# Start-up reordering of the sync queue's loads and stores, the first batch's adapter-factor rounding slots, and the GpSimd split of the shared weight

A Trainium2 kernel in raw Bass, reviewed for correctness before it was run.

## The reference

~~~python
import numpy as np
import jax
import jax.numpy as jnp
def _softmax(x, axis=-1):
    return jax.nn.softmax(x, axis=axis)
def _gelu(x):
    return jax.nn.gelu(x, approximate=True)
def _silu(x):
    return jax.nn.silu(x)
def _sigmoid(x):
    return jax.nn.sigmoid(x)
def _layernorm(x, axis=-1, eps=1e-05):
    m = jnp.mean(x, axis=axis, keepdims=True)
    v = jnp.var(x, axis=axis, keepdims=True)
    return (x - m) / jnp.sqrt(v + eps)
def _scatter_add(tgt, idx, src, axis=0):
    return tgt.at[idx].add(src)
def _segment_sum(src, seg, n):
    return jax.ops.segment_sum(src, seg, n)
kernel_name = 'mk_cond_resid_d4_seqx_r4_4a759b'
def setup_inputs(seed: int=0):
    np.random.seed(seed)
    _w = jnp.asarray
    def _rec_inputs():
        import jax
        import jax.numpy as jnp
        _rk = jax.random.key(seed)
        x = -7.109e-05 + 0.9999 * jax.random.normal(jax.random.fold_in(_rk, 1), (8, 256, 1024), jnp.float32)
        _lenS = 256 - jax.random.randint(jax.random.fold_in(_rk, 7), (8,), 0, max(1, 256 // 4) + 1, jnp.int32)
        _lenS2 = 256 - jax.random.randint(jax.random.fold_in(_rk, 8), (8,), 0, max(1, 256 // 4) + 1, jnp.int32)
        condB_thresholds = jax.random.uniform(jax.random.fold_in(_rk, 11), (8,), jnp.float32, 0.0, 1.82799)
        condB_deltas = jax.random.uniform(jax.random.fold_in(_rk, 12), (8,), jnp.float32, 0.0, 0.0232459)
        condB_zeropoints = jax.random.uniform(jax.random.fold_in(_rk, 13), (8,), jnp.float32, 0.0, 243)
        itok_B_3_7 = jax.random.randint(jax.random.fold_in(_rk, 14), (8,), 3, 8, jnp.int32)
        itok_B_0_2 = jax.random.randint(jax.random.fold_in(_rk, 15), (8,), 0, 3, jnp.int32)
        return (x, condB_thresholds, condB_deltas, condB_zeropoints, itok_B_3_7, itok_B_0_2)
    x, condB_thresholds, condB_deltas, condB_zeropoints, itok_B_3_7, itok_B_0_2 = _rec_inputs()
    def _L0_cond_setup():
        import jax, jax.numpy as jnp
        import numpy as np
        N_LEVELS = 64
        key = jax.random.key(seed)
        k1, k2, k3, k4 = jax.random.split(key, 4)
        x = jax.random.normal(k1, (4, 1024, 1024), dtype=jnp.float32)
        G = 4
        thresholds = jnp.sort(jax.random.uniform(k2, (G,), minval=0.2, maxval=3.0))[::-1].astype(jnp.float32)
        deltas = (jax.random.uniform(k3, (G,)) * 0.02 + 0.005).astype(jnp.float32)
        zero_points = jnp.round(jax.random.uniform(k4, (G,)) * (N_LEVELS - 1)).astype(jnp.float32)
        return {'x': x, 'thresholds': thresholds, 'deltas': deltas, 'zero_points': zero_points}
    _L0_cond_all = _L0_cond_setup()
    _L0_cond_in = {k: v for k, v in _L0_cond_all.items() if k in ()}
    del _L0_cond_all
    def _L1_cond_setup():
        import jax, jax.numpy as jnp
        import numpy as np
        MAX_LORAS, OUT, IN = (8, 1024, 1024)
        B, S = (4, 512)
        key = jax.random.key(seed)
        k1, k2, k3 = jax.random.split(key, 3)
        x = jax.random.normal(k1, (B, S, IN), dtype=jnp.float32)
        weight = jax.random.normal(k2, (MAX_LORAS, OUT, IN), dtype=jnp.float32) * 0.02
        adapter_ids = jax.random.randint(k3, (B,), 0, MAX_LORAS, dtype=jnp.int32)
        return {'x': x, 'weight': weight, 'adapter_ids': adapter_ids}
    _L1_cond_all = _L1_cond_setup()
    _L1_cond_in = {k: v for k, v in _L1_cond_all.items() if k in ('weight',)}
    del _L1_cond_all
    def _L2_cond_setup():
        import jax, jax.numpy as jnp
        import numpy as np
        B, S, D_IN, D_OUT = (4, 512, 1024, 1024)
        R, NUM_LABELERS = (32, 5)
        LORA_SCALING = 16 / 32
        key = jax.random.key(seed)
        k1, k2, k3, k4, k5 = jax.random.split(key, 5)
        x = jax.random.normal(k1, (B, S, D_IN), dtype=jnp.float32)
        labeler_index = jax.random.randint(k2, (B,), 0, NUM_LABELERS, dtype=jnp.int64)
        W = jax.random.normal(k3, (D_OUT, D_IN), dtype=jnp.float32) * 0.02
        lora_A = jax.random.normal(k4, (NUM_LABELERS, D_IN, R), dtype=jnp.float32) * 0.02
        lora_B_w = jax.random.normal(k5, (D_OUT, R), dtype=jnp.float32) * 0.02
        return {'x': x, 'labeler_index': labeler_index, 'W': W, 'lora_A': lora_A, 'lora_B_w': lora_B_w}
    _L2_cond_all = _L2_cond_setup()
    _L2_cond_in = {k: v for k, v in _L2_cond_all.items() if k in ('W', 'lora_A', 'lora_B_w')}
    del _L2_cond_all
    def _L3_cond_setup():
        import jax, jax.numpy as jnp
        import numpy as np
        RANK = 16
        ALPHA = 16.0
        SCALING = ALPHA / RANK
        N_ADAPTERS = 8
        IN_F = 1024
        OUT_F = 1024
        BATCH = 4
        SEQ = 512
        key = jax.random.key(seed)
        kx, ka, kb, ki = jax.random.split(key, 4)
        x = jax.random.normal(kx, (BATCH, SEQ, IN_F), dtype=jnp.float32)
        A = jax.random.normal(ka, (N_ADAPTERS, OUT_F, RANK), dtype=jnp.float32) * 0.02
        B = jax.random.normal(kb, (N_ADAPTERS, RANK, IN_F), dtype=jnp.float32) * 0.02
        adapter_ids = jax.random.randint(ki, (BATCH,), 0, N_ADAPTERS, dtype=jnp.int32)
        return {'x': x, 'A': A, 'B': B, 'adapter_ids': adapter_ids}
    _L3_cond_all = _L3_cond_setup()
    _L3_cond_in = {k: v for k, v in _L3_cond_all.items() if k in ('A', 'B')}
    del _L3_cond_all
    return {'x': x, 'condB_thresholds': condB_thresholds, 'condB_deltas': condB_deltas, 'condB_zeropoints': condB_zeropoints, 'itok_B_3_7': itok_B_3_7, 'itok_B_0_2': itok_B_0_2, 'L1_cond_weight': _L1_cond_in['weight'], 'L2_cond_W': _L2_cond_in['W'], 'L2_cond_lora_A': _L2_cond_in['lora_A'], 'L2_cond_lora_B_w': _L2_cond_in['lora_B_w'], 'L3_cond_A': _L3_cond_in['A'], 'L3_cond_B': _L3_cond_in['B']}
def reference(x, condB_thresholds, condB_deltas, condB_zeropoints, itok_B_3_7, itok_B_0_2, L1_cond_weight, L2_cond_W, L2_cond_lora_A, L2_cond_lora_B_w, L3_cond_A, L3_cond_B):
    import jax
    import jax.numpy as jnp
    def _L0_cond_ref(x, thresholds, deltas, zero_points):
        import jax, jax.numpy as jnp
        import numpy as np
        N_LEVELS = 64
        G = thresholds.shape[0]
        gi = jnp.sum(jnp.abs(x)[..., None] <= thresholds, axis=-1)
        idx = jnp.minimum(gi, G - 1)
        d = deltas[idx]
        zp = zero_points[idx]
        x_quant = jnp.clip(jnp.round(x / d) + zp, 0, N_LEVELS - 1)
        x_dequant = (x_quant - zp) * d
        return jnp.where(gi == G, jnp.float32(0), x_dequant)
    def _L1_cond_ref(x, weight, adapter_ids):
        import jax, jax.numpy as jnp
        import numpy as np
        MAX_LORAS, OUT, IN = (8, 1024, 1024)
        B, S = (4, 512)
        w = weight[adapter_ids]
        return jnp.einsum('bsi,boi->bso', x, w)
    def _L2_cond_ref(x, labeler_index, W, lora_A, lora_B_w):
        import jax, jax.numpy as jnp
        import numpy as np
        B, S, D_IN, D_OUT = (4, 512, 1024, 1024)
        R, NUM_LABELERS = (32, 5)
        LORA_SCALING = 16 / 32
        base = jnp.einsum('bsi,oi->bso', x, W)
        labelers_A = lora_A[labeler_index]
        low = jnp.einsum('bsi,bir->bsr', x, labelers_A)
        delta = jnp.einsum('bsr,or->bso', low, lora_B_w) * LORA_SCALING
        return base + delta
    def _L3_cond_ref(x, A, B, adapter_ids):
        import jax, jax.numpy as jnp
        import numpy as np
        RANK = 16
        ALPHA = 16.0
        SCALING = ALPHA / RANK
        N_ADAPTERS = 8
        IN_F = 1024
        OUT_F = 1024
        BATCH = 4
        SEQ = 512
        B_sel = B[adapter_ids]
        A_sel = A[adapter_ids]
        Bx = jnp.einsum('bni,bri->bnr', x, B_sel)
        out = jnp.einsum('bnr,bor->bno', Bx, A_sel)
        return out * SCALING
    x = x + _L0_cond_ref(x, condB_thresholds, condB_deltas, condB_zeropoints)
    x = x + _L1_cond_ref(x, L1_cond_weight, itok_B_3_7)
    x = x + _L2_cond_ref(x, itok_B_0_2, L2_cond_W, L2_cond_lora_A, L2_cond_lora_B_w)
    x = x + _L3_cond_ref(x, L3_cond_A, L3_cond_B, itok_B_3_7)
    return x
_drawn_inputs = setup_inputs
def setup_inputs(seed=0):
    import zlib
    import numpy as np
    out = dict(_drawn_inputs(seed))
    spreads = {}
    factors = {}
    for name, (base, spread) in spreads.items():
        noise = np.random.default_rng([zlib.crc32(name.encode()), seed]).standard_normal(out[name].shape)
        drawn = base * np.exp(spread * noise) if base else spread * noise
        out[name] = jnp.asarray(drawn.astype(out[name].dtype))
    for name, factor in factors.items():
        out[name] = (out[name] * factor).astype(out[name].dtype)
    return out
~~~

## The kernel before

This version passed the check below.

~~~python
import concourse.bass as bass
from concourse import mybir
from contextlib import ExitStack
def quantised_residual_adapter_stack(nc, x, params, w1, w2t, w2n, b3t, b2n, b2r, a3, la, ids_b, ids_a,
                                     own_rows, low_scale, ident, out, e_dram, g_dram):
    f32, f32r, bf16, i16 = mybir.dt.float32, mybir.dt.float32r, mybir.dt.bfloat16, mybir.dt.int16
    ALU = mybir.AluOpType
    ACT = mybir.ActivationFunctionType
    P = 128
    B, _, KT, T = x.shape
    OT = KT
    G = params.shape[2]
    NA = w1.shape[0]
    NL = la.shape[0]
    R2 = b2n.shape[2]
    R3 = a3.shape[0] // NA
    R = R2 + R3
    D = KT * P
    HALF = KT // 2
    CH = HALF * T
    TOP_LEVEL = 63.0
    MAGIC = 1.5 * 2.0 ** 23
    PAIRS = OT // 2
    OUT_BANKS = 2
    STEPS = 2 * G
    MASKS = STEPS - 2
    DUP = 64
    EH = NA * R2 // P
    LAST = B - 1
    TQ, MK = 4, 2
    ctx = ExitStack()
    with ctx:
        def sb(name, shape, dt=f32):
            return ctx.enter_context(nc.sbuf_tensor(name, shape, dt))
        def pb(name):
            return ctx.enter_context(nc.psum_tensor(name, [P, 512], f32))
        def sem(name):
            return ctx.enter_context(nc.semaphore(name))
        def chunk(t, c):
            return t[:, c * HALF:(c + 1) * HALF, :].rearrange("p k t -> p (k t)")
        xin = sb("xin", [P, KT, T])
        x1 = sb("x1", [P, KT, T])
        x2 = sb("x2", [P, 2, 2 * T])
        x2h = sb("x2h", [P, KT, T], f32r)
        x2l = sb("x2l", [P, KT, T], f32r)
        outb = sb("outb", [P, PAIRS, 2 * T])
        w1b = sb("w1b", [P, OT, KT * P])
        w2h = sb("w2h", [P, OT, KT * P], f32r)
        w2l = sb("w2l", [P, OT, KT * P], f32r)
        stage = sb("stage", [P, 2, KT * P])
        absx = sb("absx", [P, CH])
        tq = sb("tq", [P, TQ, CH])
        uq = sb("uq", [P, 2, CH])
        mask = sb("mask", [P, MK, CH], bf16)
        y = sb("y", [P, CH])
        par = sb("par", [P, 3, G])
        top = sb("top", [P, 8])
        negtop = sb("negtop", [P, 8])
        rdelta = sb("rdelta", [P, G])
        ylow = sb("ylow", [P, G])
        yhigh = sb("yhigh", [P, G])
        magic = sb("magic", [P, 1])
        top_spare = sb("top_spare", [P, 2])
        lscale = sb("lscale", [P, 1])
        ua = sb("ua", [P, D])
        uhh = sb("uhh", [P, D], f32r)
        ul0 = sb("ul0", [P, D], f32r)
        va = sb("va", [P, KT, R2])
        vg = sb("vg", [P, KT, R3])
        vh = sb("vh", [P, KT, P], f32r)
        vl = sb("vl", [P, KT, P], f32r)
        lowh = sb("lowh", [P, T], f32r)
        lows = sb("lows", [P, T], f32r)
        ycut = uq[:, 1, :]
        b3s = chunk(x1, 1).rearrange("p (k r) -> p k r", k=KT)
        a3s = outb[:, 0:2, :].rearrange("p j t -> p (j t)")
        b2s = outb[:, 2, 0:KT * R2].rearrange("p (k r) -> p k r", k=KT)
        rows = outb[:, 2, KT * R2:KT * R2 + NA]
        eye = outb[:, 3, 0:P]
        gsb = ua[:, :].rearrange("p (a k r) -> p a k r", a=NA, k=KT)
        b2rep = stage[:, 1, :]
        w2g = w1b
        dmask = va[:, :, :].rearrange("p k r -> p (k r)").rearrange("p (a r) -> p a r", a=NA)
        e_place = [x2[:, 0, :], x2[:, 1, :], outb[:, 0, :], outb[:, 1, :]]
        x2_bank = [pb(f"x2_bank{i}") for i in range(PAIRS)]
        out_bank = [pb(f"out_bank{i}") for i in range(OUT_BANKS)]
        low_bank = pb("low_bank")
        de_bank = pb("de_bank")
        e_bank = [x2_bank[PAIRS - 2], x2_bank[PAIRS - 1], low_bank, de_bank]
        par_in = sem("par_in")
        x_in = [sem(f"x_in{c}") for c in range(2)]
        w1_in = [sem(f"w1_in{j}") for j in range(OT // 2)]
        ua_zero = sem("ua_zero")
        b_in = sem("b_in")
        small_in = sem("small_in")
        w2g_in = [sem(f"w2g_in{j}") for j in range(KT // 2)]
        stage_in = [sem(f"stage_in{c}") for c in range(2)]
        u_in = sem("u_in")
        v_in = sem("v_in")
        store_done = [sem(f"store_done{c}") for c in range(2)]
        pads = sem("pads")
        par_step = sem("par_step")
        negtop_ready = sem("negtop_ready")
        abs_ready = sem("abs_ready")
        t_ready = sem("t_ready")
        mask_ready = sem("mask_ready")
        u_ready = sem("u_ready")
        clamped = sem("clamped")
        y_ready = sem("y_ready")
        y_cut = sem("y_cut")
        x1_ready = sem("x1_ready")
        pair_done = sem("pair_done")
        x2_ready = sem("x2_ready")
        out_ready = sem("out_ready")
        e_out = sem("e_out")
        diag_ready = sem("diag_ready")
        x2h_ready = sem("x2h_ready")
        x2l_ready = sem("x2l_ready")
        vh_ready = sem("vh_ready")
        vl_ready = sem("vl_ready")
        uh_ready = sem("uh_ready")
        ul_ready = sem("ul_ready")
        low_done = sem("low_done")
        lowh_ready = sem("lowh_ready")
        lows_ready = sem("lows_ready")
        d_done = sem("d_done")
        dmask_ready = sem("dmask_ready")
        g_tiles = sem("g_tiles")
        g_ready = sem("g_ready")
        e_done = sem("e_done")
        e_ready = sem("e_ready")
        w2h_ready = sem("w2h_ready")
        w2l_ready = sem("w2l_ready")
        block = ctx.enter_context(nc.Block())
        def group_of(s):
            return G - 1 - s % G
        def selections(b, s):
            return MASKS * b + s - s // G
        def x2_pairs(n):
            return PAIRS + n
        def out_pairs(n):
            return OUT_BANKS + n
        @block.sync
        def _(sp):
            def load_x(b, c):
                cut = slice(c * HALF, (c + 1) * HALF)
                sp.dma_start(xin[:, cut, :], x[bass.ds(b, 1), :, cut, :].rearrange("b p k t -> (b p) k t")) \
                    .then_inc(x_in[c], 16)
            def load_w1(a, j):
                sp.dma_start(w1b[:, 2 * j:2 * j + 2, :],
                             w1[bass.ds(a, 1), :, 2 * j:2 * j + 2, :].rearrange("a p j n -> (a p) j n")) \
                    .then_inc(w1_in[j], 16)
            def load_u(a):
                for r in (0, DUP):
                    sp.dma_start(ua[r:r + R2, :], e_dram[bass.ds(a, 1)].rearrange("a r n -> (a r) n")) \
                        .then_inc(u_in, 16)
                    sp.dma_start(ua[r + R2:r + R, :], a3[bass.ds(a * R3, R3), :]).then_inc(u_in, 16)
            def load_v(a, lab):
                sp.dma_start(va[:, :, :], la[bass.ds(lab, 1)].rearrange("a p k r -> (a p) k r")) \
                    .then_inc(v_in, 16)
                sp.dma_start(vg[:, :, :], g_dram[bass.ds(a, 1)].rearrange("a p k r -> (a p) k r")) \
                    .then_inc(v_in, 16)
            def ids_of(b):
                a = sp.value_load(ids_a[0:1, bass.ds(b, 1)], min_val=0, max_val=NA - 1)
                lab = sp.value_load(ids_b[0:1, bass.ds(b, 1)], min_val=0, max_val=NL - 1)
                return a, lab
            def store(b, c):
                sp.dma_start(out[bass.ds(b, 1), :, 2 * c:2 * c + 2, :].rearrange("b p j t -> (b p) j t"),
                             outb[:, 2 * c:2 * c + 2, :]).then_inc(store_done[c], 16)
            def load_w2g(i):
                sp.dma_start(w2g[:, i:i + 2, :], w2n[i:i + 2].rearrange("i p n -> p i n")).then_inc(w2g_in[i // 2], 16)
            sp.dma_start(par[:, :, :], params[:, :, :]).then_inc(par_in, 16)
            load_x(0, 0)
            for dst, src in ((b3s, b3t), (b2s, b2n), (eye, ident), (rows, own_rows)):
                sp.dma_start(dst, src).then_inc(b_in, 16)
            load_x(0, 1)
            load_w2g(0)
            for dst, src in ((lscale[:, :], low_scale), (a3s, a3), (b2rep, b2r)):
                sp.dma_start(dst, src).then_inc(small_in, 16)
            for i in range(2, KT, 2):
                load_w2g(i)
            a0, lab0 = ids_of(0)
            def store_e(e, done):
                h, n = divmod(e, 2)
                sp.wait_ge(e_ready, e + 1)
                sp.dma_start(e_dram.rearrange("(h a) r n -> h (a r) n", h=EH)[h, :, n * 512:(n + 1) * 512],
                             e_place[e]).then_inc(done, 16)
            def load_w2(i):
                sp.dma_start(stage[:, i % 2, :], w2t[i, :, :]).then_inc(stage_in[i % 2], 16)
            load_w2(0)
            for j in range(PAIRS):
                sp.wait_ge(g_tiles, 2 * (j + 1))
                load_w1(a0, j)
            sp.wait_ge(e_done, 2 * EH)
            load_w2(1)
            sp.wait_ge(x1_ready, 1)
            load_x(1, 0)
            sp.wait_ge(g_ready, 2)
            sp.dma_start(g_dram.rearrange("a p k r -> p a k r"), gsb[:, :, :, :]).then_inc(store_done[0], 16)
            for e in range(2 * EH - 1):
                store_e(e, e_out)
            store_e(2 * EH - 1, store_done[1])
            for i in range(2, OT):
                sp.wait_ge(w2l_ready, i - 1)
                load_w2(i)
                if i == 2:
                    sp.wait_ge(store_done[0], 16)
                    sp.wait_ge(store_done[1], 16)
                    sp.wait_ge(e_out, 16 * (2 * EH - 1))
                    load_v(a0, lab0)
                    sp.wait_ge(ua_zero, 1)
                    load_u(a0)
            sp.wait_ge(x1_ready, 2)
            load_x(1, 1)
            def next_batch(b, ahead):
                a, lab = ids_of(b + 1)
                for j in range(PAIRS):
                    sp.wait_ge(pair_done, 2 * PAIRS * b + j + 1)
                    load_w1(a, j)
                if ahead:
                    sp.wait_ge(x1_ready, 2 * (b + 1) + 1)
                    load_x(b + 2, 0)
                sp.wait_ge(vl_ready, 4 * (b + 1))
                sp.wait_ge(ul_ready, b + 1)
                load_v(a, lab)
                load_u(a)
                for c in range(2):
                    sp.wait_ge(out_ready, out_pairs(PAIRS * b + 2 * c + 2))
                    store(b, c)
                if ahead:
                    sp.wait_ge(x1_ready, 2 * (b + 1) + 2)
                    load_x(b + 2, 1)
            with sp.Fori(0, LAST - 1) as b:
                next_batch(b, True)
            next_batch(LAST - 1, False)
            for c in range(2):
                sp.wait_ge(out_ready, out_pairs(PAIRS * LAST + 2 * c + 2))
                store(LAST, c)
            for c in range(2):
                sp.wait_ge(store_done[c], 16 * (B + 1))
        @block.gpsimd
        def _(pool):
            nc.gpsimd.memset(vh[:, :, :].bitcast(f32), 0.0).then_inc(pads, 1)
            nc.gpsimd.memset(vl[:, :, :].bitcast(f32), 0.0).then_inc(pads, 1)
            nc.gpsimd.memset(ul0[:, :].bitcast(f32), 0.0).then_inc(pads, 1)
            pool.wait_ge(b_in, 64)
            for o in range(OT):
                pool.wait_ge(stage_in[o % 2], 16 * (o // 2 + 1))
                diag = stage[:, o % 2, o * P:(o + 1) * P]
                nc.gpsimd.tensor_tensor(diag, diag, eye, ALU.add).then_inc(diag_ready, 1)
                pool.wait_ge(diag_ready, o + 1)
                nc.gpsimd.tensor_copy(w2h[:, o, :], stage[:, o % 2, :]).then_inc(w2h_ready, 1)
                pool.wait_ge(w2h_ready, o + 1)
                nc.gpsimd.tensor_tensor(w2l[:, o, :], stage[:, o % 2, :], w2h[:, o, :].bitcast(f32),
                                        ALU.subtract).then_inc(w2l_ready, 1)
                if o == 0:
                    pool.wait_ge(store_done[0], 16)
                    nc.gpsimd.memset(ua[:, :], 0.0).then_inc(ua_zero, 1)
        D_AT, G_AT, E_AT = 6, (7, 11), (11, 12, 13, 13)
        FIRST, SECOND, LATER = range(3)
        ACT_V, DVE_V = (None, 2, 2), (2, 3, 3)
        ACT_U, DVE_U = (None, 4, 4), (8, 5, 5)
        ACT_X2, DVE_X2 = ((5, 6, 7, 8), (6, 7, 8, 9), (8, 9, 10, 11)), ((4, 5, 6, 7), (5, 6, 7, 8), (7, 8, 9, 10))
        ACT_LOW, DVE_LOW = (9, 10, 12), (9, 10, 12)
        ACT_OUT = ((11, 12, STEPS + 3, STEPS + 5), (12, 13, STEPS + 3, STEPS + 5), (14, 15, STEPS + 3, STEPS + 5))
        @block.scalar
        def _(act):
            def multiple(b, s, first=False):
                c, g = s // G, group_of(s)
                if s % G == 0:
                    act.wait_ge(x_in[c], 16 * (b + 1))
                if not (first and s < TQ):
                    act.wait_ge(clamped, STEPS * b + s - TQ + 1)
                nc.scalar.activation(tq[:, s % TQ, :], chunk(xin, c), ACT.Identity, bias=magic[:, 0:1],
                                     scale=rdelta[:, g:g + 1]).then_inc(t_ready, 1)
            def exceeds(b, s, first=False):
                c, g = s // G, group_of(s)
                if s % G == 1:
                    if not (first and c == 0):
                        act.wait_ge(y_cut, 2 * b + c)
                    nc.scalar.activation(absx[:, :], chunk(xin, c), ACT.Abs).then_inc(abs_ready, 1)
                    act.wait_ge(abs_ready, 2 * b + c + 1)
                if s % G:
                    if first and s == 1:
                        act.wait_ge(negtop_ready, 1)
                    if not (first and s <= MK):
                        act.wait_ge(y_ready, selections(b, s - MK))
                    nc.scalar.activation(mask[:, s % MK, :], absx[:, :], ACT.Relu,
                                         bias=negtop[:, g:g + 1], scale=1.0).then_inc(mask_ready, 1)
            def quantiser(b, s, first=False):
                multiple(b, s, first)
                if s >= 2:
                    exceeds(b, s - 2, first)
                elif not first:
                    exceeds(b - 1, s - 2 + STEPS)
            def round_x2(b, j):
                act.wait_ge(x2_ready, x2_pairs(PAIRS * b + j + 1))
                nc.scalar.activation(x2h[:, 2 * j:2 * j + 2, :].rearrange("p k t -> p (k t)"),
                                     x2[:, j % 2, :], ACT.Copy).then_inc(x2h_ready, 1)
            def round_v(b, first):
                act.wait_ge(v_in, 32 * (b + 1))
                if not first:
                    act.wait_ge(low_done, b)
                for c in (0, DUP):
                    nc.scalar.activation(vh[:, :, c:c + R2], va[:, :, :], ACT.Copy).then_inc(vh_ready, 1)
                    nc.scalar.activation(vh[:, :, c + R2:c + R], vg[:, :, :], ACT.Copy).then_inc(vh_ready, 1)
            def round_u(b, first):
                act.wait_ge(u_in, 64 * (b + 1))
                if not first:
                    act.wait_ge(pair_done, 2 * PAIRS * b)
                nc.scalar.activation(uhh[:, :], ua[:, :], ACT.Copy).then_inc(uh_ready, 1)
            def round_low(b):
                act.wait_ge(low_done, b + 1)
                nc.scalar.activation(lowh[:, :], low_bank[:, 0:T], ACT.Copy, scale=lscale[:, 0:1]) \
                    .then_inc(lowh_ready, 1)
                nc.scalar.activation(lows[0:DUP, :], low_bank[0:DUP, 0:T], ACT.Copy,
                                     scale=lscale[0:DUP, 0:1]).then_inc(lowh_ready, 1)
            def finish_out(b, j):
                if j % 2 == 0:
                    act.wait_ge(store_done[j // 2], 16 * (b + 1))
                act.wait_ge(pair_done, 2 * PAIRS * b + PAIRS + j + 1)
                nc.scalar.activation(outb[:, j, :], out_bank[j % OUT_BANKS][:, :], ACT.Copy) \
                    .then_inc(out_ready, 1)
            def adapters_part(s):
                if s == D_AT:
                    act.wait_ge(b_in, 64)
                    act.wait_ge(d_done, 1)
                    for a in range(NA):
                        nc.scalar.activation(dmask[:, a, :], de_bank[:, 0:R2], ACT.Copy,
                                             scale=rows[:, a:a + 1]).then_inc(dmask_ready, 1)
                for h in range(2):
                    if s == G_AT[h]:
                        act.wait_ge(g_tiles, HALF * (h + 1))
                        nc.scalar.activation(gsb[:, :, h * HALF:(h + 1) * HALF, :],
                                             out_bank[h][:, :].rearrange("p (i a r) -> p a i r", i=HALF, a=NA),
                                             ACT.Copy).then_inc(g_ready, 1)
                for e in range(2 * EH):
                    if s == E_AT[e]:
                        act.wait_ge(e_done, e + 1 if e < 2 else 2 * EH)
                        nc.scalar.activation(e_place[e], e_bank[e][:, :], ACT.Copy).then_inc(e_ready, 1)
            act.wait_ge(par_step, 1)
            nc.scalar.activation(negtop[:, :], top[:, :], ACT.Copy, scale=-1.0).then_inc(negtop_ready, 1)
            act.wait_ge(par_step, 6)
            for s in range(STEPS):
                quantiser(0, s, True)
                adapters_part(s)
            quantiser(1, 0)
            act.wait_ge(pads, 4)
            round_v(0, True)
            quantiser(1, 1)
            round_u(0, True)
            def batch(b, slots, kind=LATER, before=LATER):
                for s in range(2, STEPS + 2):
                    if s < 2 + slots:
                        quantiser(b + 1 + s // STEPS, s % STEPS)
                    elif slots:
                        exceeds(b + 1, s - 2)
                    if s == ACT_V[kind]:
                        round_v(b, False)
                    if s == ACT_U[kind]:
                        round_u(b, False)
                    for j in range(PAIRS):
                        if s == ACT_X2[kind][j]:
                            round_x2(b, j)
                    if s == ACT_LOW[kind]:
                        round_low(b)
                    for j in range(PAIRS):
                        if s == ACT_OUT[kind][j]:
                            finish_out(b, j)
                        elif kind != FIRST and s == ACT_OUT[before][j] - STEPS:
                            finish_out(b - 1, j)
            batch(0, STEPS, FIRST)
            batch(1, STEPS, SECOND, FIRST)
            with act.Fori(2, LAST - 1) as b:
                batch(b, STEPS)
            batch(LAST - 1, STEPS - 2)
            batch(LAST, 0)
            for j in range(PAIRS):
                if ACT_OUT[LATER][j] >= STEPS + 2:
                    finish_out(LAST, j)
        @block.vector
        def _(dve):
            def value(b, s):
                g = group_of(s)
                dve.wait_ge(t_ready, STEPS * b + s + 1)
                nc.vector.tensor_scalar(tq[:, s % TQ, :], tq[:, s % TQ, :], -MAGIC, par[:, 1, g:g + 1],
                                        ALU.add, ALU.mult).then_inc(u_ready, 1)
            def clamp(b, s, first=False):
                g = group_of(s)
                dve.wait_ge(u_ready, STEPS * b + s + 1)
                if s % G == 1 and not (first and s == 1):
                    dve.wait_ge(x1_ready, 2 * b + s // G)
                clamped_y = uq[:, s % 2, :] if s % G else y[:, :]
                nc.vector.tensor_scalar(clamped_y, tq[:, s % TQ, :], ylow[:, g:g + 1], yhigh[:, g:g + 1],
                                        ALU.max, ALU.min).then_inc(clamped, 1)
            def await_selection(b, s, first=False):
                if s % G:
                    dve.wait_ge(clamped, STEPS * b + s + 1)
                    dve.wait_ge(mask_ready, selections(b, s))
                    if not (first and s == 1):
                        dve.wait_ge(y_ready, selections(b, s - 1))
            def select(s):
                if s % G:
                    nc.vector.copy_predicated(y[:, :], mask[:, s % MK, :].bitcast(i16), uq[:, s % 2, :]) \
                        .then_inc(y_ready, 1)
            def cut_y(b, c):
                dve.wait_ge(y_ready, selections(b, G * (c + 1) - 1))
                nc.vector.scalar_tensor_tensor(ycut, absx[:, :], top[:, G - 1:G], y[:, :],
                                               ALU.is_gt, ALU.mult).then_inc(y_cut, 1)
            def add_y(b, c):
                dve.wait_ge(y_cut, 2 * b + c + 1)
                nc.vector.tensor_tensor(chunk(x1, c), chunk(xin, c), ycut, ALU.add).then_inc(x1_ready, 1)
            def quantiser(b, s, first=False, meanwhile=None):
                def back(n):
                    return (b, s - n) if s >= n else None if first else (b - 1, s - n + STEPS)
                to_clamp, to_select = back(1), back(2)
                ends_chunk = s % G == 1 and to_select is not None
                if ends_chunk and not meanwhile:
                    await_selection(*to_select, first)
                value(b, s)
                if ends_chunk and meanwhile:
                    await_selection(*to_select, first)
                    meanwhile()
                if to_select and not ends_chunk:
                    await_selection(*to_select, first)
                if to_clamp and not ends_chunk:
                    clamp(*to_clamp, first)
                    if meanwhile:
                        meanwhile()
                if to_select:
                    select(to_select[1])
                if ends_chunk:
                    chunk_before = (to_select[0], to_select[1] // G)
                    cut_y(*chunk_before)
                    dve.wait_ge(y_cut, 2 * chunk_before[0] + chunk_before[1] + 1)
                    clamp(*to_clamp)
                    add_y(*chunk_before)
            def flush(b):
                await_selection(b, STEPS - 2)
                clamp(b, STEPS - 1)
                select(STEPS - 2)
                await_selection(b, STEPS - 1)
                select(STEPS - 1)
                cut_y(b, 1)
                add_y(b, 1)
            def finish_x2(b, j):
                dve.wait_ge(pair_done, 2 * PAIRS * b + j + 1)
                if j >= 2:
                    dve.wait_ge(x2l_ready, PAIRS * b + j - 1)
                nc.vector.tensor_tensor(x2[:, j % 2, :], x2_bank[j][:, :],
                                        x1[:, 2 * j:2 * j + 2, :].rearrange("p k t -> p (k t)"), ALU.add) \
                    .then_inc(x2_ready, 1)
            def split_x2(b, j):
                dve.wait_ge(x2h_ready, PAIRS * b + j + 1)
                pair = slice(2 * j, 2 * j + 2)
                nc.vector.tensor_tensor(x2l[:, pair, :].rearrange("p k t -> p (k t)"), x2[:, j % 2, :],
                                        x2h[:, pair, :].rearrange("p k t -> p (k t)").bitcast(f32),
                                        ALU.subtract).then_inc(x2l_ready, 1)
            def split_v(b):
                dve.wait_ge(vh_ready, 4 * (b + 1))
                for c in (0, DUP):
                    for src, lo, hi in ((va, c, c + R2), (vg, c + R2, c + R)):
                        nc.vector.tensor_tensor(vl[:, :, lo:hi], src[:, :, :], vh[:, :, lo:hi].bitcast(f32),
                                                ALU.subtract).then_inc(vl_ready, 1)
            def split_u(b):
                dve.wait_ge(uh_ready, b + 1)
                nc.vector.tensor_tensor(ul0[0:DUP, :], ua[0:DUP, :], uhh[0:DUP, :].bitcast(f32),
                                        ALU.subtract).then_inc(ul_ready, 1)
            def split_low(b):
                dve.wait_ge(lowh_ready, 2 * (b + 1))
                nc.vector.scalar_tensor_tensor(lows[DUP:P, :], low_bank[DUP:P, 0:T], lscale[DUP:P, 0:1],
                                               lowh[DUP:P, :].bitcast(f32), ALU.mult, ALU.subtract) \
                    .then_inc(lows_ready, 1)
            nc.vector.memset(magic[:, :], MAGIC).then_inc(pads, 1)
            dve.wait_ge(par_in, 16)
            nc.vector.max(top[:, :], par[:, 0, :]).then_inc(par_step, 1)
            nc.vector.reciprocal(rdelta[:, :], par[:, 1, :]).then_inc(par_step, 1)
            nc.vector.tensor_scalar(ylow[:, :], par[:, 2, :], -1.0, None, ALU.mult).then_inc(par_step, 1)
            nc.vector.tensor_scalar(yhigh[:, :], par[:, 2, :], -1.0, TOP_LEVEL, ALU.mult, ALU.add) \
                .then_inc(par_step, 1)
            dve.wait_ge(par_step, 4)
            nc.vector.tensor_tensor(ylow[:, :], ylow[:, :], par[:, 1, :], ALU.mult).then_inc(par_step, 1)
            nc.vector.tensor_tensor(yhigh[:, :], yhigh[:, :], par[:, 1, :], ALU.mult).then_inc(par_step, 1)
            nc.vector.memset(top_spare[:, 0:1], 0.0).then_inc(x2_ready, PAIRS)
            nc.vector.memset(top_spare[:, 1:2], 0.0).then_inc(out_ready, OUT_BANKS)
            dve.wait_ge(par_step, 6)
            for s in range(STEPS):
                quantiser(0, s, True)
            quantiser(1, 0)
            def batch(b, steps, kind=LATER):
                for s in range(1, STEPS + 1):
                    if s == DVE_V[kind]:
                        split_v(b)
                    if s == DVE_U[kind]:
                        split_u(b)
                    if s == DVE_LOW[kind]:
                        split_low(b)
                    for j in range(PAIRS):
                        if s == DVE_X2[kind][j]:
                            finish_x2(b, j)
                    split = (lambda: split_x2(b, DVE_X2[kind].index(s))) if s in DVE_X2[kind] else None
                    if s < 1 + steps:
                        quantiser(b + 1 + s // STEPS, s % STEPS, meanwhile=split)
                    elif split:
                        split()
            batch(0, STEPS, FIRST)
            batch(1, STEPS, SECOND)
            with dve.Fori(2, LAST - 1) as b:
                batch(b, STEPS)
            batch(LAST - 1, STEPS - 1)
            flush(LAST)
            batch(LAST, 0)
        @block.tensor
        def _(pe):
            pe.wait_ge(b_in, 64)
            for k in range(KT):
                last = nc.tensor.matmul(de_bank[:, 0:R2], b3s[:, k, :], b2s[:, k, :],
                                        start=(k == 0), stop=(k == KT - 1))
            last.then_inc(d_done, 1)
            def adapters_e(e):
                per = P // R2
                h, n = divmod(e, 2)
                half = slice(n * 512, (n + 1) * 512)
                nc.tensor.matmul(e_bank[e][:, :], eye, b2rep[:, half], start=True, stop=False)
                nc.tensor.matmul(e_bank[e][:, :], dmask[:, h * per:(h + 1) * per, :].rearrange("p a r -> p (a r)"),
                                 a3s[:, half], start=False, stop=True).then_inc(e_done, 1)
            for i in range(KT):
                if i % 2 == 0:
                    pe.wait_ge(w2g_in[i // 2], 16)
                into = out_bank[i // HALF][:, (i % HALF) * P:(i % HALF + 1) * P]
                nc.tensor.matmul(into, eye, b3s[:, i, :], start=True, stop=False)
                for o in range(OT):
                    last = nc.tensor.matmul(into, w2g[:, i, o * P:(o + 1) * P], b3s[:, o, :],
                                            start=False, stop=(o == OT - 1))
                last.then_inc(g_tiles, 1)
            pe.wait_ge(dmask_ready, NA)
            pe.wait_ge(small_in, 48)
            for e in range(2 * EH):
                adapters_e(e)
            def product(b, o, tiles):
                into = out_bank[o // 2 % OUT_BANKS][:, (o % 2) * T:(o % 2 + 1) * T]
                for k in tiles:
                    cut = slice(k * P, (k + 1) * P)
                    for i, (w, xs) in enumerate(((w2h, x2h), (w2l, x2h), (w2h, x2l))):
                        nc.tensor.matmul(into, w[:, o, cut], xs[:, k, :], start=(o % 2 == 0 and k == 0 and i == 0),
                                         stop=False, skip_group_check=True)
            def v_x2(tiles):
                for k in tiles:
                    for i, (v, xs) in enumerate(((vh, x2h), (vl, x2h), (vh, x2l))):
                        last = nc.tensor.matmul(low_bank[:, 0:T], v[:, k, :], xs[:, k, :],
                                                start=(k == 0 and i == 0), stop=(k == KT - 1 and i == 2),
                                                skip_group_check=True)
                return last
            def u_low(j):
                for q in (2 * j, 2 * j + 1):
                    into = out_bank[j % OUT_BANKS][:, (q % 2) * T:(q % 2 + 1) * T]
                    cut = slice(q * P, (q + 1) * P)
                    nc.tensor.matmul(into, uhh[:, cut], lows[:, :], start=False, stop=False, skip_group_check=True)
                    last = nc.tensor.matmul(into, ul0[:, cut], lows[:, :], start=False, stop=True,
                                            skip_group_check=True)
                last.then_inc(pair_done, 1)
            def batch(b, w2_comes=False):
                for c in range(2):
                    pe.wait_ge(x1_ready, 2 * b + c + 1)
                    for o in range(OT):
                        j = o // 2
                        if c == 0 and o % 2 == 0:
                            pe.wait_ge(w1_in[j], 16 * (b + 1))
                            pe.wait_ge(x2_ready, PAIRS * b + j + 1)
                            if w2_comes and j >= PAIRS - 2:
                                pe.wait_ge(e_ready, j - (PAIRS - 2) + 1)
                        for k in range(c * HALF, (c + 1) * HALF):
                            last = nc.tensor.matmul(x2_bank[j][:, (o % 2) * T:(o % 2 + 1) * T],
                                                    w1b[:, o, k * P:(k + 1) * P], x1[:, k, :],
                                                    start=(o % 2 == 0 and k == 0), stop=(k == KT - 1),
                                                    skip_group_check=True)
                        if c == 1 and o % 2 == 1:
                            last.then_inc(pair_done, 1)
                early, late = range(KT - 2), range(KT - 2, KT)
                pe.wait_ge(vl_ready, 4 * (b + 1))
                pe.wait_ge(x2l_ready, PAIRS * (b + 1) - 1)
                v_x2(early)
                pe.wait_ge(out_ready, PAIRS * b + 1)
                for o in range(2):
                    if w2_comes:
                        pe.wait_ge(w2l_ready, o + 1)
                    product(b, o, early)
                pe.wait_ge(x2l_ready, PAIRS * (b + 1))
                v_x2(late).then_inc(low_done, 1)
                for o in range(OT):
                    if o % 2 == 0 and o:
                        pe.wait_ge(out_ready, PAIRS * b + o // 2 + 1)
                    if w2_comes and o >= 2:
                        pe.wait_ge(w2l_ready, o + 1)
                    product(b, o, range(KT) if o >= 2 else late)
                    if o == 2:
                        pe.wait_ge(lows_ready, b + 1)
                        pe.wait_ge(ul_ready, b + 1)
                        u_low(0)
                    elif o % 2 == 1 and o > 1:
                        u_low(o // 2)
            pe.wait_ge(g_ready, 2)
            batch(0, True)
            with pe.Fori(1, B) as b:
                batch(b)
def kernel(**inputs):
    import numpy as np
    import concourse.bacc as bacc
    from concourse.bass_utils import run_bass_kernel_spmd
    P = 128
    x = np.asarray(inputs["x"])
    B, T, D = x.shape
    KT = D // P
    w1 = np.asarray(inputs["L1_cond_weight"])
    w2 = np.asarray(inputs["L2_cond_W"])
    la = np.asarray(inputs["L2_cond_lora_A"])
    b2 = np.asarray(inputs["L2_cond_lora_B_w"])
    a3 = np.asarray(inputs["L3_cond_A"])
    b3 = np.asarray(inputs["L3_cond_B"])
    NA, NL, R2, R3 = w1.shape[0], la.shape[0], la.shape[2], a3.shape[2]
    params = np.stack([np.asarray(inputs[n]) for n in
                       ("condB_thresholds", "condB_deltas", "condB_zeropoints")])
    row = np.arange(P)
    arrays = {
        "x": x.reshape(B, T, KT, P).transpose(0, 3, 2, 1),
        "params": np.broadcast_to(params, (P,) + params.shape),
        "w1": w1.reshape(NA, KT, P, KT, P).transpose(0, 4, 1, 3, 2).reshape(NA, P, KT, D),
        "w2t": w2.reshape(KT, P, KT, P).transpose(0, 3, 2, 1).reshape(KT, P, D),
        "w2n": w2.reshape(KT, P, KT, P).transpose(2, 1, 0, 3).reshape(KT, P, D),
        "b3t": b3.reshape(NA * R3, KT, P).transpose(2, 1, 0),
        "b2n": b2.reshape(KT, P, R2).transpose(1, 0, 2),
        "b2r": np.tile(b2.T, (P // R2, 1)),
        "a3": a3.transpose(0, 2, 1).reshape(NA * R3, D),
        "la": la.reshape(NL, KT, P, R2).transpose(0, 2, 1, 3),
        "ids_b": np.asarray(inputs["itok_B_0_2"]).reshape(1, B),
        "ids_a": np.asarray(inputs["itok_B_3_7"]).reshape(1, B),
        "own_rows": (row[:, None] // R3 == np.arange(NA)).astype(np.float32),
        "ident": np.eye(P, dtype=np.float32),
        "low_scale": np.where(row % 64 < R2, 0.5, 1.0).astype(np.float32)[:, None],
    }
    arrays = {n: np.ascontiguousarray(a) for n, a in arrays.items()}
    nc = bacc.Bacc("TRN2", target_bir_lowering=False, num_devices=1)
    args = {n: nc.dram_tensor(n, a.shape, mybir.dt.from_np(a.dtype), kind="ExternalInput").ap()
            for n, a in arrays.items()}
    args["out"] = nc.dram_tensor("out", (B, P, KT // 2, 2 * T), mybir.dt.float32, kind="ExternalOutput").ap()
    args["e_dram"] = nc.dram_tensor("e_dram", (NA, R2, D), mybir.dt.float32, kind="Internal").ap()
    args["g_dram"] = nc.dram_tensor("g_dram", (NA, P, KT, R3), mybir.dt.float32, kind="Internal").ap()
    quantised_residual_adapter_stack(nc, **args)
    r = run_bass_kernel_spmd(nc, [arrays], core_ids=[0])
    got = np.asarray(r.results[0]["out"]).reshape(B, P, KT, T)
    return np.ascontiguousarray(got.transpose(0, 3, 2, 1).reshape(B, T, D))
~~~

## The change

The change shortens the ramp into the first batch. The sync queue stores G and fetches the next batch's first x chunk before it waits for the E products. It fetches the second x chunk halfway through the shared-weight loads instead of after them. ScalarE no longer rounds the first adapter factors between quantiser steps ahead of batch 0; it does so in that batch's own slots, as later batches do, with VectorE's `split_v` one step later. GpSimd forms the high part of the shared weight with a multiply by 1.0 instead of a copy.

~~~diff
--- before.py
+++ after.py
@@ -190,18 +190,21 @@
             load_w2(0)
             for j in range(PAIRS):
                 sp.wait_ge(g_tiles, 2 * (j + 1))
                 load_w1(a0, j)
+            sp.wait_ge(g_ready, 2)
+            sp.dma_start(g_dram.rearrange("a p k r -> p a k r"), gsb[:, :, :, :]).then_inc(store_done[0], 16)
+            sp.wait_ge(x1_ready, 1)
+            load_x(1, 0)
             sp.wait_ge(e_done, 2 * EH)
             load_w2(1)
-            sp.wait_ge(x1_ready, 1)
-            load_x(1, 0)
-            sp.wait_ge(g_ready, 2)
-            sp.dma_start(g_dram.rearrange("a p k r -> p a k r"), gsb[:, :, :, :]).then_inc(store_done[0], 16)
             for e in range(2 * EH - 1):
                 store_e(e, e_out)
             store_e(2 * EH - 1, store_done[1])
             for i in range(2, OT):
+                if i == OT // 2:
+                    sp.wait_ge(x1_ready, 2)
+                    load_x(1, 1)
                 sp.wait_ge(w2l_ready, i - 1)
                 load_w2(i)
                 if i == 2:
                     sp.wait_ge(store_done[0], 16)
@@ -209,10 +212,8 @@
                     sp.wait_ge(e_out, 16 * (2 * EH - 1))
                     load_v(a0, lab0)
                     sp.wait_ge(ua_zero, 1)
                     load_u(a0)
-            sp.wait_ge(x1_ready, 2)
-            load_x(1, 1)
             def next_batch(b, ahead):
                 a, lab = ids_of(b + 1)
                 for j in range(PAIRS):
                     sp.wait_ge(pair_done, 2 * PAIRS * b + j + 1)
@@ -248,19 +249,20 @@
                 pool.wait_ge(stage_in[o % 2], 16 * (o // 2 + 1))
                 diag = stage[:, o % 2, o * P:(o + 1) * P]
                 nc.gpsimd.tensor_tensor(diag, diag, eye, ALU.add).then_inc(diag_ready, 1)
                 pool.wait_ge(diag_ready, o + 1)
-                nc.gpsimd.tensor_copy(w2h[:, o, :], stage[:, o % 2, :]).then_inc(w2h_ready, 1)
+                nc.gpsimd.tensor_scalar(w2h[:, o, :], stage[:, o % 2, :], 1.0, None, ALU.mult) \
+                    .then_inc(w2h_ready, 1)
                 pool.wait_ge(w2h_ready, o + 1)
                 nc.gpsimd.tensor_tensor(w2l[:, o, :], stage[:, o % 2, :], w2h[:, o, :].bitcast(f32),
                                         ALU.subtract).then_inc(w2l_ready, 1)
                 if o == 0:
                     pool.wait_ge(store_done[0], 16)
                     nc.gpsimd.memset(ua[:, :], 0.0).then_inc(ua_zero, 1)
         D_AT, G_AT, E_AT = 6, (7, 11), (11, 12, 13, 13)
         FIRST, SECOND, LATER = range(3)
-        ACT_V, DVE_V = (None, 2, 2), (2, 3, 3)
-        ACT_U, DVE_U = (None, 4, 4), (8, 5, 5)
+        ACT_V, DVE_V = (2, 2, 2), (3, 3, 3)
+        ACT_U, DVE_U = (4, 4, 4), (8, 5, 5)
         ACT_X2, DVE_X2 = ((5, 6, 7, 8), (6, 7, 8, 9), (8, 9, 10, 11)), ((4, 5, 6, 7), (5, 6, 7, 8), (7, 8, 9, 10))
         ACT_LOW, DVE_LOW = (9, 10, 12), (9, 10, 12)
         ACT_OUT = ((11, 12, STEPS + 3, STEPS + 5), (12, 13, STEPS + 3, STEPS + 5), (14, 15, STEPS + 3, STEPS + 5))
         @block.scalar
@@ -344,22 +346,20 @@
             for s in range(STEPS):
                 quantiser(0, s, True)
                 adapters_part(s)
             quantiser(1, 0)
+            quantiser(1, 1)
             act.wait_ge(pads, 4)
-            round_v(0, True)
-            quantiser(1, 1)
-            round_u(0, True)
             def batch(b, slots, kind=LATER, before=LATER):
                 for s in range(2, STEPS + 2):
                     if s < 2 + slots:
                         quantiser(b + 1 + s // STEPS, s % STEPS)
                     elif slots:
                         exceeds(b + 1, s - 2)
                     if s == ACT_V[kind]:
-                        round_v(b, False)
+                        round_v(b, kind == FIRST)
                     if s == ACT_U[kind]:
-                        round_u(b, False)
+                        round_u(b, kind == FIRST)
                     for j in range(PAIRS):
                         if s == ACT_X2[kind][j]:
                             round_x2(b, j)
                     if s == ACT_LOW[kind]:
~~~

## The check

The check is the build for the chip, then a run in the instruction-level simulator with its race detector on. The run must end, and the outputs must be finite and agree with the reference within bounds. The ways it can end:

A. it passes
B. a data race: two accesses to the same memory (SBUF, PSUM or DRAM) that nothing orders, a PSUM bank conflict among them
C. a semaphore race: a wait that different increments can meet, or an increment or clear that is not ordered with a wait and can change what the wait sees
D. deadlock or hang: instructions wait on each other for ever, whether the build finds the cycle, the simulator stops, or the run times out
E. NaN or inf turns up in an output or on the way
F. wrong values: finite, but they differ from the reference by more than the check allows
G. a read of memory that was never written or still holds another tile's data, or an access out of bounds
H. the build refuses the kernel: no space, an operand or instruction that the hardware rules do not allow, or a check of the builder such as low-precision accumulation
I. the chip stops the program with an error

## The review, before the run

Constants: STEPS=16, G=8, PAIRS=4, EH=2, OT=8, B=8.

**Deadlock, the greatest risk, since blocking waits moved on three queues.**
- SP now waits `g_ready, 2`, then `x1_ready, 1`, then `e_done, 4`. ScalarE raises g_ready at s=7 and s=11 from g_tiles 4 and 8, which need only w2g, b3s and eye, all issued earlier. VectorE raises x1_ready to 1 at step 9 of batch 0, using only batch 0's x. PE's E products need dmask and `small_in, 48`. None of these needs `load_w2(1)` or an E store, so the order is sound.
- GpSimd stops after o=0 on `store_done[0], 16`. The G store feeding it now comes earlier. Its o=1 needs `load_w2(1)`, which still follows.
- At i=4 SP waits `x1_ready, 2`. VectorE produces it in `quantiser(1, 1)`, which needs t_ready 18 and the mask of (0,15). ScalarE now emits both in `quantiser(1, 1)` directly after `quantiser(1, 0)`, which needs only `load_x(1, 0)`. VectorE reaches it at s=1, before `split_v` at s=3. The factor loads are already issued at i=2.
- ScalarE blocks at s=2 on v_in 32 and at s=4 on u_in 64. SP meets both at i=2, after w2l_ready 1, store_done, e_out 48 and ua_zero. None depends on ScalarE past its prologue.
- VectorE s=3 needs vh_ready 4 from ScalarE s=2, where `multiple(1,2)` wants clamped 15, already reached. VectorE s=4 needs t_ready 21 and the mask of (1,2), both issued before `round_u`. `split_x2(0,0)` needs `round_x2` at ScalarE s=5, which needs clamped 18 and y_ready 15, from VectorE s=2 and s=3. No cycle.

**Aliased buffers.**
- x2 slots 0 and 1 hold E pieces until their DMAs finish. VectorE first overwrites x2 at s=4. Its `split_v` at s=3 has waited on vh_ready, hence on v_in, which SP issues only after `e_out, 48`. Had DVE_V moved past 4 this link would be lost; at 3 it holds.
- outb slots 0 and 1 (a3s, then E) are rewritten at ScalarE s=11 and s=12, after its v_in wait, so both E stores have finished.
- stage slot 1 (b2rep) is reloaded only after `e_done, 2 * EH`. va (dmask) is reloaded later still.
- ua: G store, store_done[0], memset, ua_zero, load_u. Unchanged.
- xin halves are refilled only after x1_ready 1 and 2, behind VectorE's add and, through t_ready and mask_ready, ScalarE's reads.
- b3s in x1's second half: ScalarE's g_tiles 8 wait at s=11 precedes the t_ready values VectorE consumes before `add_y(0, 1)`.
- vh, vl, ul0 padding: `pads, 4` still precedes `round_v`, and VectorE's writes follow vh_ready and uh_ready.

**Counts.** vh_ready gains 4 and uh_ready 1 per batch, as before. `round_v(b, kind == FIRST)` skips the low_done wait for batch 0 only; `round_u` skips the pair_done wait likewise. v_in is 32 and u_in 64 per batch. Each x_in gains exactly one load for batch 1; the loop still loads batches 2 to 7.

**PSUM.** low_bank's E copy at ScalarE s=13 precedes vh_ready and, through it, vl_ready, which PE awaits before `v_x2`. No new overlap.

**Numerics and operand rules.** Multiplying by 1.0 is exact before the float32r write, and w2l subtracts the w2h actually stored, so the split remains consistent. The argument form `1.0, None, ALU.mult` matches VectorE's ylow line, and GpSimd already writes float32r through tensor_tensor. Both operands are in SBUF. The diag_ready and w2h_ready waits remain.

Least trusted: `nc.gpsimd.tensor_scalar(w2h[:, o, :], ...)`, the only new engine, instruction and dtype combination; a refusal or missing rounding would come from there. Next is the x2 reuse margin of one VectorE step.

Chances: A 90%, B 3%, C 1%, D 2%, E 0.5%, F 1%, G 0.5%, H 1.5%, I 0.5%.
Forecast: A.

## The result

The version passed the check.

## An earlier try

An earlier version of this change failed with a data race:

~~~text
RaceCondition: Single-core race (core 0)
WRITE(xin) without proper synchronization with prior op READ(xin) which is Activation instruction #70, but this WRITE is only synchronized with Activation instructions through #49. The current op is SDMA packets on HWDGE queue of SP (qSPDynamicHW) engines 0,1,2,3,4,5,6,7,8,9,10,11,12,13,14,15 (#39 on engine 0).
Prior Instruction I-583 : ACT Activation wait:S[clamped]>=21 out=[dt.float32@tq_set:[[4096, 128], [1, 1024]]] in=[dt.float32@xin_set+1024:[[2048, 128], [1, 1024]], dt.float32@magic_set:[[1, 128], [1, 1]], dt.float32@rdelta_set+7:[[8, 128], [1, 1]], 0] func=ActivationFunctionType.Identity  update:S[t_ready]++1
Current Instruction I-170 :  SP DMACopy wait:S[x1_ready]>=2 out=[dt.float32@xin_set+1024:[[2048, 128], [1, 1024]]] in=[dt.float32@x_set+263168:[[2048, 128], [1, 1024]]] queue=qSPDynamicHW mode=Copy oob_is_err=True cce_op=AluOpType.bypass single_packet=False ant_dge_precooked=True  update:S[x_in1]+=16
~~~

From that version to this one:

~~~diff
--- before.py
+++ after.py
@@ -213,8 +213,6 @@
                     load_v(a0, lab0)
                     sp.wait_ge(ua_zero, 1)
                     load_u(a0)
-            sp.wait_ge(x1_ready, 2)
-            load_x(1, 1)
             def next_batch(b, ahead):
                 a, lab = ids_of(b + 1)
                 for j in range(PAIRS):
~~~

## Which parts matter

Each of these was run through the same check:

- the change without its part at lines 194 to 199 (from `sp.wait_ge(e_done, 2 * EH)`) of the kernel before: passed the check
- the change without its part at lines 204 to 204 (from `sp.wait_ge(w2l_ready, i - 1)`) of the kernel before: deadlocked ("DeadlockException: Deadlock detected! / simulate(): machine quiescent with 44 timeline(s) still parked — deadlock: /   core 0 I-1279: parked on SemWait { wait: SyncWait { sync_type: semaphore, id: 136, ant_name: Some("x2h_ready"), wait_mode: sem_ge_imm, wait_value: Some(4), wait_reg: None }, receive_overhead_ns: 7 }")
- the change without its part at lines 252 to 252 (from `nc.gpsimd.tensor_copy(w2h[:, o, :], stage[:, o % 2, :]).then_inc(w2h_r`) of the kernel before: passed the check

## Why

**The x refill.** The place the runs single out is `load_x(1, 1)`. It overwrites the second half of `xin`, which ScalarE reads through `chunk(xin, 1)`. This version issues it once, at `if i == OT // 2:`, behind `sp.wait_ge(x1_ready, 2)`. VectorE raises x1_ready to 2 in `add_y(0, 1)`, inside its `quantiser(1, 1)`. By then it has consumed the tq tiles and masks that ScalarE made from batch 0's second half, so no old read is open.

The earlier try kept a second `load_x(1, 1)` after the loop, behind the same wait. The count was already 2, so that wait held nothing back. The report's read waits on `S[clamped]>=21`. `STEPS * b + s - TQ + 1` gives 21 at b=1, s=8, the first ScalarE read of batch 1's second half. The write's source offset 263168 is 128·8·256 + 1024, batch 1's second half. That read itself waits for `x_in[1]` to reach 32, which the first copy supplies; nothing orders the duplicate against it. Removing those two lines is the only difference from the try to this version, which passed.

**The opposite slip.** Leaving out the insertion keeps the deletion after the loop, so batch 1's second half is never loaded. In VectorE's `batch(0, ...)`, `split_x2(0, 3)` sits at s=7 and waits for x2h_ready 4. The fourth increment is ScalarE's `round_x2(0, 3)` at s=8, which stands after `quantiser(1, 8)` in that trip. That quantiser first waits for `x_in[1]` 32, and only batch 0's 16 arrived. So VectorE waits on ScalarE, and ScalarE on a copy never issued. The value 4 matches the printed wait.

**Rounding moved into batch 0.** SP now waits for x1_ready 2 inside the weight loop. ScalarE emits `quantiser(1, 1)` before any wait on v_in or u_in, so that count does not depend on the factor loads. SP issued those at i=2, before i=4, in any case. ScalarE then needs v_in 32 at s=2 and u_in 64 at s=4, both coming. `round_v(b, kind == FIRST)` and its `round_u` twin skip waits on a previous batch that does not exist.

**E pieces in x2.** The DMAs may still be reading x2 when `batch(0, ...)` begins. SP waits for `e_out` 48 before `load_v`; ScalarE's `round_v` waits for v_in; VectorE's `split_v` at s=3 waits for vh_ready; `finish_x2(0, 0)` follows at s=4. A DVE_V entry above 4 for batch 0 would lose this path, but a second one would remain: VectorE's `value(1, 3)` at s=3 waits for t_ready 20, which ScalarE raises after the v_in wait of its s=2 (not run).

**The G store and first-half load moved up.** `g_ready, 2` and `x1_ready, 1` depend on neither `load_w2(1)` nor the E stores. The run without this reordering also passed, so both orders pass the check.

**GpSimd.** Multiplying by 1.0 feeds the same float32r write, and w2l subtracts the stored w2h. The run with the old `tensor_copy` passed too.

**Not settled.** No run takes out the slot-table edits or the prologue move alone, so their safety rests on the trace above and the full pass. No times are shown, so whether the ramp became shorter is open.

## On a chip

A simulator pass does not show how the chip's GpSimd rounds when `tensor_scalar` writes a float32r tile; nothing shown settles that. The Trainium skill's page "GPSIMD Engine Reference" says consecutive Pool instructions are no barrier between its cores; the code keeps the `diag_ready` and `w2h_ready` waits between the dependent steps. Whether the reordering saves time on a chip is not shown either.

## The review in hindsight

The forecast was right. The step that decided it was counting the moved load: "Each x_in gains exactly one load for batch 1". The earlier try had two such loads and raced; the run without the insertion had none and deadlocked. The review also showed that x1_ready 2 comes from `quantiser(1, 1)`, which ScalarE now emits before it waits for the factors, and this closes the new wait inside the weight loop.

One flaw is the ranking. It gave least trust to `nc.gpsimd.tensor_scalar(w2h[:, o, :], ...)`, yet the check passes with either instruction. The exposed place was the moved `load_x(1, 1)`, whose insertion and deletion must go together; the review traced its wait and its refill, but gave its count one clause and did not say what a duplicate or a missing copy would do. Its second choice, the x2 reuse margin, follows a path that holds, but it overlooks the second path through t_ready 20, so the margin is wider than it says; no run tests it.

## What to carry to other kernels

When a load moves to another point in a queue, count its issues over the whole program: exactly one per buffer fill. A duplicate behind the same semaphore threshold is not held back, because the count has already been reached, and it can overwrite data that the next phase may still be reading, as in the earlier try. A missing copy can park an engine that may be one step away from the wait the deadlock report names, as in the run without the insertion; follow that engine back to its first unmet wait.
